# A change to a kernel

A Trainium2 kernel in Tile. Each change is traced through the code before it is run; then its result is given, and at the end why.

## The reference

~~~python
import numpy as np
import jax
import jax.numpy as jnp
def _softmax(x, axis=-1):
    return jax.nn.softmax(x, axis=axis)
def _gelu(x):
    return jax.nn.gelu(x, approximate=True)
def _silu(x):
    return jax.nn.silu(x)
def _sigmoid(x):
    return jax.nn.sigmoid(x)
def _layernorm(x, axis=-1, eps=1e-05):
    m = jnp.mean(x, axis=axis, keepdims=True)
    v = jnp.var(x, axis=axis, keepdims=True)
    return (x - m) / jnp.sqrt(v + eps)
def _scatter_add(tgt, idx, src, axis=0):
    return tgt.at[idx].add(src)
def _segment_sum(src, seg, n):
    return jax.ops.segment_sum(src, seg, n)
kernel_name = 'mk_gnn_resnorm_d1_gnn_r8_b42399'
def setup_inputs(seed: int=0):
    np.random.seed(seed)
    _w = jnp.asarray
    def _rec_inputs():
        import jax
        import jax.numpy as jnp
        _gk = jax.random.key(seed)
        x = -0.000202 + 1 * jax.random.normal(jax.random.fold_in(_gk, 1), (12500, 128), jnp.float32)
        _s = jax.random.randint(jax.random.fold_in(_gk, 2), (200000,), 0, 12500, jnp.int32)
        _d = jax.random.randint(jax.random.fold_in(_gk, 3), (200000,), 0, 12500, jnp.int32)
        _loop = jnp.arange(12500, dtype=jnp.int32)
        src = jnp.concatenate([_s, _d, _loop])
        dst = jnp.concatenate([_d, _s, _loop])
        _o = jnp.argsort(dst, stable=True)
        src = src[_o]
        dst = dst[_o]
        return (x, src, dst)
    x, src, dst = _rec_inputs()
    def _L0_gnn_setup():
        import jax, jax.numpy as jnp
        import numpy as np
        N_NODES = 6250
        N_EDGES = 100000
        IN_FEAT = 128
        OUT_FEAT = 128
        key = jax.random.key(seed)
        ks = jax.random.split(key, 9)
        s = 1.0 / np.sqrt(IN_FEAT)
        return {'x': jax.random.normal(ks[0], (N_NODES, IN_FEAT), dtype=jnp.float32), 'src': jax.random.randint(ks[1], (N_EDGES,), 0, N_NODES), 'dst': jax.random.randint(ks[2], (N_EDGES,), 0, N_NODES), 'W1': jax.random.uniform(ks[3], (IN_FEAT, OUT_FEAT), jnp.float32, -s, s), 'b1': jax.random.uniform(ks[4], (OUT_FEAT,), jnp.float32, -s, s), 'W2': jax.random.uniform(ks[5], (OUT_FEAT, 1), jnp.float32, -s, s), 'b2': jax.random.uniform(ks[6], (1,), jnp.float32, -s, s), 'W4': jax.random.uniform(ks[7], (IN_FEAT, OUT_FEAT), jnp.float32, -s, s), 'b4': jax.random.uniform(ks[8], (OUT_FEAT,), jnp.float32, -s, s)}
    _L0_gnn_all = _L0_gnn_setup()
    _L0_gnn_in = {k: v for k, v in _L0_gnn_all.items() if k in ('W1', 'b1', 'W2', 'b2', 'W4', 'b4')}
    del _L0_gnn_all
    return {'x': x, 'src': src, 'dst': dst, 'L0_gnn_W1': _L0_gnn_in['W1'], 'L0_gnn_b1': _L0_gnn_in['b1'], 'L0_gnn_W2': _L0_gnn_in['W2'], 'L0_gnn_b2': _L0_gnn_in['b2'], 'L0_gnn_W4': _L0_gnn_in['W4'], 'L0_gnn_b4': _L0_gnn_in['b4']}
def reference(x, src, dst, L0_gnn_W1, L0_gnn_b1, L0_gnn_W2, L0_gnn_b2, L0_gnn_W4, L0_gnn_b4):
    import jax
    import jax.numpy as jnp
    def _L0_gnn_ref(x, src, dst, W1, b1, W2, b2, W4, b4):
        import jax, jax.numpy as jnp
        import numpy as np
        N_NODES = 6250
        N_EDGES = 100000
        IN_FEAT = 128
        OUT_FEAT = 128
        n_nodes = x.shape[0]
        theta = x[dst] - x[src]
        w = jax.nn.sigmoid(jax.nn.relu(theta @ W1 + b1) @ W2 + b2)
        w_theta = w * theta
        agg = jax.ops.segment_sum(w_theta, dst, num_segments=n_nodes)
        indeg = jax.ops.segment_sum(jnp.ones((dst.shape[0], 1), x.dtype), dst, num_segments=n_nodes)
        return agg + indeg * (x @ W4 + b4)
    x = _layernorm(x + _L0_gnn_ref(x, src, dst, L0_gnn_W1, L0_gnn_b1, L0_gnn_W2, L0_gnn_b2, L0_gnn_W4, L0_gnn_b4), axis=-1)
    return x
_drawn_inputs = setup_inputs
def setup_inputs(seed=0):
    import zlib
    import numpy as np
    out = dict(_drawn_inputs(seed))
    spreads = {}
    factors = {'L0_gnn_b1': 26.638}
    for name, (base, spread) in spreads.items():
        noise = np.random.default_rng([zlib.crc32(name.encode()), seed]).standard_normal(out[name].shape)
        drawn = base * np.exp(spread * noise) if base else spread * noise
        out[name] = jnp.asarray(drawn.astype(out[name].dtype))
    for name, factor in factors.items():
        out[name] = (out[name] * factor).astype(out[name].dtype)
    return out
~~~

## The kernel

This version passes the check below. Parts that the changes do not touch are left out, as marked.

~~~python
from contextlib import ExitStack, contextmanager
import concourse.bass as bass
import concourse.tile as tile
from concourse import mybir
from concourse.bass import IndirectOffsetOnAxis, ds
from concourse.masks import make_identity
# ... lines 7 to 12 stand in the diff
OP = mybir.AluOpType
AX = mybir.AxisListType
SP = mybir.EngineType.SP
P = 128
D = 128
K = 8
BE = K * P
SUB = 2
WB = 96
SW = 41
AW = 130
G = 4
TC = 8
TG = 7
NZ = 9
AHEAD = 4
# ... lines 29 to 40 stand in the diff
EPS = 1e-5
@with_exitstack
def gnn_resnorm(
# ... lines 44 to 55 left out
):
    nc = tc.nc
    N = x.shape[0]
    E = src.shape[0]
    E1 = PLAIN * BE
    NS = PLAIN - (E1 - E) // CE
    NF = PLAIN + (E - E1) // CE
# ... lines 63 to 73 left out
    const = ctx.enter_context(tc.tile_pool(name="const", bufs=1))
    dram = ctx.enter_context(tc.tile_pool(name="dram", bufs=1, space=bass.MemoryType.DRAM))
    z = dram.tile([N, 2 * D], F32, name="z")
    ep = ctx.enter_context(tc.tile_pool(name="edges", bufs=1))
    pp = ctx.enter_context(tc.tile_pool(name="placed", bufs=2))
    sets = [(s0, min(P, NS - s0), min(P, NF - s0)) for s0 in range(PLAIN, NS, P)]
# ... lines 80 to 82 left out
    def set_of(s):
        s0 = 0 if s < PLAIN else PLAIN + (s - PLAIN) // P * P
# ... lines 85 to 90 left out
    def load(i):
        s0, n, full = sets[i]
        es = ep.tile([P, CE], I32, name="es")
# ... lines 94 to 122 left out
    ident = const.tile([P, P], F32, name="ident")
# ... lines 124 to 129 left out
    b4_r, b1_r, w2_r = rows["b4_r"], rows["b1_r"], rows["w2_r"]
    b2_c = const.tile([P, 1], F32, name="b2_c")
    nc.sync.dma_start(b2_c, bass.AP(tensor=b2.tensor, offset=b2.offset, ap=[[0, P], [1, 1]]))
    nc.sync.dma_start(wts[:, 1, :], W4)
    src_g = load_first(src, FIRST, MORE)
    dst_g = load_first(dst, FIRST, MORE)
# ... lines 136 to 139 left out
    iota_p = const.tile([P, 1], F32, name="iota_p")
    nc.gpsimd.iota(iota_p, pattern=[[0, 1]], base=0, channel_multiplier=1,
                   allow_small_or_imprecise_dtypes=True)
# ... lines 143 to 149 stand in the diff
    nc.vector.memset(ones_r, 1.0)
    cps = ctx.enter_context(tc.tile_pool(name="ps_c", bufs=1, space=bass.MemoryType.PSUM))
    fix = cps.tile([P, 512], F32, name="fix")
# ... lines 153 to 168 stand in the diff
            nc.vector.tensor_scalar(c, iota_p, float(n), v, op0=OP.is_ge, op1=OP.mult)
            return c
        ge = [at_least(f"ge{i}", i * SW) for i in range(4)]
# ... lines 172 to 177 left out
        nc.vector.memset(to, 1.0)
# ... lines 179 to 210 left out
        at = behind[WB:, 3 * SW:3 * SW + 3]
        nc.vector.tensor_scalar(at, lag[WB:, 3 * SW:3 * SW + 3], float(WB - 3 * SW), 4.25,
                                op0=OP.is_equal, op1=OP.mult)
        nc.vector.tensor_scalar(at, at, -4.0, None, op0=OP.add)
        place_w = const.tile([P, 1], F32, name="place_w")
        nc.vector.tensor_scalar(place_w, iota_p, -float(P), None, op0=OP.add)
        node_c = const.tile([P, 1], F32, name="node_c")
        nc.vector.tensor_scalar(node_c, iota_p, float(HT), None, op0=OP.mult)
        nc.vector.tensor_scalar(nid, iota_row[:, :HT], node_c, None, op0=OP.add)
        pair = const.tile([P, P // SUB], BF16, name="pair")
        nc.vector.tensor_add(pair, ident[:, 0::2], ident[:, 1::2])
        turn = []
        for h in range(SUB):
# ... lines 224 to 241 stand in the diff
    def tiles(s):
        return K if s < NF else KT
    def rows_of(s):
        if s < NH:
            t = zbuf[s // 2].rearrange("p k d -> p (k d)")[:, (s % 2) * BE:(s % 2 + 1) * BE]
# ... lines 247 to 250 left out
    def gather(s):
        (src_i, _, _), i = set_of(s)
        for k in range(tiles(s)):
# ... lines 254 to 257 left out
            at = (s * K + k) * 4 * len(chunks) // (NH * K) - 6
            if s < NH and 0 <= at < len(table_steps):
                waits.append((table_steps[at], mybir.DependencyClass.Sync))
# ... lines 261 to 264 left out
            gathers.append(ins)
    base_b = const.tile([1, NK], I32, name="base_b")
    base_f = const.tile([1, NS], F32, name="base_f")
    first_c = const.tile([P, NS], F32, name="first_c")
    base_c = const.tile([P, NK, SUB], F32, name="base_c")
    base_cs = base_c.rearrange("p b h -> p (b h)")
# ... lines 271 to 277 stand in the diff
        nc.vector.tensor_scalar(base_b[:, b0:b1_], base_r[:, c0:c1:SUB], float(N - WB), None,
                                op0=OP.min)
        nc.vector.tensor_copy(base_f[:, c0:c1], base_r[:, c0:c1])
        pb = ps.tile([P, G, P], F32, name="pw").rearrange("p g d -> p (g d)")[:, :c1 - c0]
        nc.tensor.matmul(pb, ones_r, base_f[:, c0:c1], start=True, stop=True)
        first = first_c[:, c0:c1]
        nc.vector.tensor_copy(first, pb)
        for h in range(SUB):
            nc.vector.tensor_scalar(base_c[:, b0:b1_, h], first[:, ::SUB],
                                    float(N - WB), None, op0=OP.min)
# ... lines 288 to 311 left out
    def first_turned(t, ps):
# ... lines 313 to 315 left out
        pt = ps.tile([P, G, P], F32, name="pw")[:, 0, :n]
# ... lines 317 to 320 left out
    def place_first_dst(s0, m, ps, t):
        pt = first_turned(t, ps)
        def spread_k(t):
            t = t[:, s0:s0 + m].rearrange("p (o s) -> p o s", o=1)
            return t.to_broadcast([P, K, m])
        o = const.tile([P, K, FIRST], F32, name="f_o")[:, :, :m]
        nc.vector.tensor_tensor(o, pt, spread_k(first_c), op=OP.subtract)
        r = const.tile([P, K, FIRST], F32, name="f_r")[:, :, :m]
        nc.vector.tensor_tensor(r, pt, spread_k(base_cs), op=OP.subtract)
        for j, t in ((1, r), (2, o)):
            nc.scalar.activation(placed[0][j][:, :, s0:s0 + m], t, AF.Copy)
        check(r, WB)
        check(o, SW)
# ... lines 334 to 340 stand in the diff
        v.tensor_scalar(c[:, 0:1], d0, -float(BIG), float(NOT * BIG), op0=OP.mult, op1=OP.add)
        v.tensor_scalar(c[:, 1:2], d0, -float(N - SW), 0.0, op0=OP.add, op1=OP.max)
        v.tensor_scalar(c[:, 1:2], c[:, 1:2], -float(NOT), None, op0=OP.add)
        v.tensor_scalar(c[:, 2:3], bb, float(N - WB), float(NOT), op0=OP.min, op1=OP.add)
# ... lines 345 to 353 stand in the diff
                               op0=OP.add, op1=OP.add)
        yield
        t = ep.tile([P, CE], F32, name="et")[:n]
        nc.scalar.activation(t, ed[:, :CE], AF.Identity, scale=float(BIG), bias=c[:, 0:1])
        C = CE // 3
        for j in range(3):
# ... lines 360 to 366 stand in the diff
            nc.scalar.activation(step, step, AF.Square, accum_out=b[:, 4 + j:5 + j])
            nc.scalar.activation(q, q, AF.Square, accum_out=b[:, 7 + j:8 + j])
            yield
        v.tensor_add(b[:, 4:5], b[:, 4:5], b[:, 5:6])
        v.tensor_add(b[:, 4:5], b[:, 4:5], b[:, 6:7])
        v.tensor_sub(b[:, 4:5], b[:, 4:5], c[:, 3:4])
        v.memset(b[:, 5:7], 0.0)
# ... lines 374 to 423 stand in the diff
            v.tensor_tensor_scan(count, out_, most[:n].to_broadcast([n, C]),
# ... lines 425 to 461 stand in the diff
        f = ep.tile([P, CE], F32, name="es")[:n]
        low = w.bitcast(U16).rearrange("p (e h) -> p e h", h=2)[:, :BE, 0]
        nc.scalar.activation(f[:, :BE], low, AF.Copy)
        yield
        for e, to in ((f, src_i), (t, rel)):
            for k0 in range(0, K, G):
                pt = ps.tile([P, G, P], F32, name="pw")
                for j in range(G):
                    nc.tensor.transpose(pt[:, j, :n], e[:, (k0 + j) * P:(k0 + j + 1) * P],
                                        ident[:n, :n])
                nc.scalar.activation(to[:, k0:k0 + G, :n], pt[:, :, :n], AF.Copy)
# ... lines 473 to 480 stand in the diff
    ) as ps_l:
        parts, blocks = {}, {}
# ... lines 483 to 488 stand in the diff
            xt = zbuf[NX + 3 + h // 2].rearrange("p k d -> p (k d)")
            xt = xt[:, h % 2 * BE:(h % 2 + 1) * BE].rearrange("p (t d) -> p t d", d=D)
            nc.scalar.dma_start(
                xt[:np_, :m, :], x[n0:n0 + np_ * m, :].rearrange("(p t) d -> p t d", t=m))
            return xt
        def table_chunk(c, xt):
            n0, np_, m = chunks[c]
            zt = zbuf[NX + c % 3]
            py = ps_h.tile([P, K, D], F32, name="ph")
            for g0 in range(0, m, G):
                g = min(G, m - g0)
                px = ps_l.tile([P, G, P], F32, name="pd" if g0 else "pw")
# ... lines 501 to 507 stand in the diff
                                          start=True, stop=True)
                table_steps.append(pe)
            dve = nc.vector.tensor_copy(zt[:np_, :m, :D], py[:np_, :m, :])
            act = nc.scalar.activation(zt[:np_, :m, D:], xt[:np_, :m, :], AF.Copy)
# ... lines 512 to 520 left out
        def load_block(b):
            base = nc.values_load(base_b[0:1, b:b + 1], engines=[SP], min_val=0, max_val=N - WB,
                                  skip_runtime_bounds_check_because="base_b is at most N - WB")
            xw = wp.tile([P, D], F32, name="xw", bufs=5)
            nc.sync.dma_start(xw[:WB], x[ds(base, WB), :])
            blocks[b] = {"base": base, "xw": xw}
            if b * SUB >= PLAIN:
                (_, _, rows_d), i = set_of(b * SUB)
                to_all = wp.tile([P, SUB, BE], BF16, name="to_all")
                nc.sync.dma_start(
# ... lines 531 to 543 stand in the diff
            nc.tensor.transpose(pw[:, :WB], d["xw"][:WB], ident[:WB, :WB])
            xwT = wp.tile([P, P], F32, name="xwT")
            nc.scalar.activation(xwT[:, :WB], pw[:, :WB], AF.Copy)
            pw = ps_l.tile([P, G, P], F32, name="pw")[:, :2, :]
            nc.tensor.matmul(pw[:WB], xwT[:, :WB], wts, start=True, stop=False)
            nc.tensor.matmul(pw[:WB, 1, :], ones_b[:, :WB], b4_3, start=False, stop=True)
            yu = yu_buf[b % len(yu_buf)]
            nc.scalar.activation(yu[:WB], pw[:WB], AF.Copy)
            d.update(u=yu[:, 1, :], yb=yu[:, 0, :])
            d["y3"] = part_y(b * SUB, SUB, d["yb"])
        def part_y(s, ns, yb):
            py = ps_l.tile([P, G, P], F32, name="pw")[:, :ns, :]
# ... lines 556 to 569 left out
        def one_hot(s, half):
# ... lines 571 to 574 left out
            if s < PLAIN:
                (_, _, off), i = set_of(s)
                pd = ps_l.tile([P, G, P], F32, name="pd")
                pd = pd.rearrange("p k e -> p (k e)").bitcast(BF16)
                pd = pd.rearrange("p (k e) -> p k e", e=P)[:, :G, :]
# ... lines 580 to 585 left out
            elif half == 0:
                n = tiles(s)
                b, h = divmod(s, SUB)
                at = blocks[b]["to_all"].rearrange("p h (k e) -> p h k e", e=P)
                gap = oh[:3 * SW, :n, :]
                nc.scalar.activation(gap, at[:3 * SW, h, :n, :], AF.Abs, bias=away[:3 * SW])
                nc.scalar.activation(gap, gap, AF.Relu, scale=-1.0, bias=1.0)
        def spread_y(s):
            d = parts[s]
            b, h = divmod(s, SUB)
            d["ph"] = ps_h.tile([P, K, D], F32, name="ph")
            for k in range(tiles(s) if s >= NH else 0):
                nc.tensor.matmul(d["ph"][:, k, :], d["oh"][:, k, :], blocks[b]["y3"][h],
                                 start=True, stop=True)
# ... lines 600 to 606 stand in the diff
        def both(s):
            d = parts[s]
            b, h = divmod(s, SUB)
            for k0 in range(0, K, G):
# ... lines 611 to 617 stand in the diff
                    nc.tensor.matmul(ph, d["oh"][:, k0 + j, :], blocks[b]["y3"][h],
                                     start=True, stop=False)
                    nc.tensor.matmul(ph, xT[:, j, :], wneg, start=False, stop=True)
        def weights(s):
            n = tiles(s)
# ... lines 623 to 629 stand in the diff
                nc.vector.scalar_tensor_tensor(
                    h, d["ph"], 0.0, w2_f.to_broadcast([P, K, D]), op0=OP.max, op1=OP.mult)
            else:
                ph = d["ph"][:, :n, :]
                nc.vector.tensor_sub(ph, ph, zs[:, :n, :D])
                nc.vector.scalar_tensor_tensor(
# ... lines 636 to 683 stand in the diff
            b, h = divmod(s, SUB)
            bd = blocks[b]
# ... lines 686 to 694 stand in the diff
                                        None, op0=OP.is_equal)
                terms.append((sh[:WB, :WB], carry[0][:WB]))
            for i, (one, w) in enumerate(terms):
                nc.tensor.matmul(pa, one, w, start=h == 0 and i == 0,
                                 stop=h == 1 and i == len(terms) - 1)
            if h:
                total(b)
        def total(b):
            d = blocks[b]
# ... lines 704 to 711 left out
        def normalize(b):
            d = blocks.pop(b)
            nc.vector.tensor_sub(own[:WB], own[:WB], d["a"][:WB, :D])
            if not batch:
                batch.append((wp.tile([P, LB, D], F32, name="v"),
                              wp.tile([P, LB, 2], F32, name="mv"), []))
            v, mv, of = batch[0]
# ... lines 719 to 726 left out
            if len(of) == LB or left < 3:
# ... lines 728 to 731 left out
                ready.extend((base, v[:WB, j, :], mv[:WB, j, 0:1], sd[:WB, j:j + 1])
                             for j, base in enumerate(of))
                batch.clear()
            for _ in range(min(1 if left >= 12 else 3, len(ready))):
                base, vb, mean, rstd = ready.pop(0)
                o = wp.tile([P, D], F32, name="o", bufs=3)
                nc.vector.tensor_scalar(o[:WB], vb, mean, rstd, op0=OP.subtract, op1=OP.mult)
                nc.sync.dma_start(out[ds(base, WB), :], o[:WB])
            assert left or not ready
        def fetch(b):
            if b < NK:
# ... lines 743 to 748 stand in the diff
            done.append(table_chunk(c, xts[c]))
        first = place_first_src(0, FIRST, ps_l, src_f)
        gathered = [0]
# ... lines 752 to 762 left out
        with after(done[1]):
            place_first_dst(0, FIRST, ps_l, dst_f)
            place_c, m12, m2, yu_buf, behind, ones_b, b4_3, hot_c = constants()
            place_w = hot_c[0]
# ... lines 767 to 775 left out
        with after(done[7]):
            bases(FIRST, NS, ps_l)
            check_bases()
            place_first_src(FIRST, MORE, ps_l, src_g)
            place_first_dst(FIRST, MORE, ps_l, dst_g)
        turns = {s0 - P + AHEAD: i for i, (s0, _, _) in enumerate(sets) if i}
        edges = {}
        with after(done[9]):
            window(0)
            for s in (0, 1):
                one_hot(s, 0)
# ... lines 787 to 804 stand in the diff
                fetch(b + 2)
                if b + 1 < NK:
                    window(b + 1)
            if s + AHEAD < NS:
                gather(s + AHEAD)
            if s >= NH and s + 2 < NS:
# ... lines 811 to 820 stand in the diff
                if s == NS - 1:
                    weighted.append(weigh(s))
            if s % SUB == 0 and b > 1:
                with after(weighted if s == NS else []):
                    normalize(b - 2)
            if s % SUB and b + 1 in hot_blocks:
# ... lines 827 to 829 left out
            if s + 2 < NS and tiles(s + 2) > G:
                one_hot(s + 2, 1)
            if s % SUB == 0 and b + 1 in hot_blocks:
# ... lines 833 to 843 stand in the diff
            normalize(NK - 1)
    bad_i = const.tile([P, 1], I32, name="bad_i")
    with tc.tile_pool(name="post_ps", bufs=1, space=bass.MemoryType.PSUM) as pps:
        one = const.tile([P, 1], F32, name="one")
        nc.vector.tensor_reduce(one, bad, AX.X, OP.max)
        pb = pps.tile([P, P], F32, name="pb2")
        nc.tensor.transpose(pb, one.to_broadcast([P, P]), ident)
        nc.vector.tensor_reduce(one, pb, AX.X, OP.max)
        nc.vector.tensor_scalar(bad_i, one, 0.0, None, op0=OP.is_gt)
# ... lines 853 to 855 left out
def any_dst(tc, x, out, src, dst, wneg, wts, b1, W2, b2_c, b4, b4_r, ident, iota_row, iota_p, eps_c):
    nc = tc.nc
    N = x.shape[0]
    E = src.shape[0]
    NT = -(-N // P)
    NF = N // P
    NR = (NT + 1) * P
    groups = [(t, min(TG, NF - t), P) for t in range(0, NF, TG)]
    if N % P:
        groups.append((NF, 1, N % P))
    with tc.tile_pool(name="g_dram", bufs=1, space=bass.MemoryType.DRAM) as dram:
        z = dram.tile([NR, 2 * D], F32, name="z")
        acc = dram.tile([NR, AW], F32, name="acc")
        with tc.tile_pool(name="g_pre", bufs=1) as ep:
# ... lines 870 to 879 left out
        with tc.tile_pool(name="g_tab", bufs=2) as tp, tc.tile_pool(
            name="g_tab_ps", bufs=2, space=bass.MemoryType.PSUM
        ) as tps:
            for t0, nt, n in groups:
                xs = tp.tile([P, TG, D], F32, name="gx")
# ... lines 885 to 890 left out
                for j in range(nt):
                    px = tps.tile([P, P], F32, name="gpx")
                    nc.tensor.transpose(px[:, :n], xs[:n, j, :], ident[:n, :n])
                    xT = tp.tile([P, P], F32, name="gxT")
# ... lines 895 to 899 left out
        with tc.tile_pool(name="gen1", bufs=1) as g1, tc.tile_pool(
            name="gen", bufs=2
        ) as gp, tc.tile_pool(name="gen_ps", bufs=2, space=bass.MemoryType.PSUM) as gps:
# ... lines 903 to 907 left out
            w2_r = g1.tile([P, D], F32, name="w2_r")
# ... lines 909 to 911 left out
            def block(e0, n_k, n_p):
# ... lines 913 to 921 left out
                for k, n in enumerate([n_p] * n_k):
# ... lines 923 to 931 left out
                    hs = gp.tile([P, D], F32, name="ghs")
                    lg = gp.tile([P, 1], F32, name="glg")
# ... lines 934 to 940 left out
                    pd = gps.tile([P, P], F32, name="gpd")
# ... lines 942 to 952 left out
                    nc.vector.scalar_tensor_tensor(
                        e[:n, :n], same[:n, :n], 1.0, lower[:n, :n], op0=OP.mult, op1=OP.mult,
                        accum_out=c[:n, 0:1])
# ... lines 956 to 958 left out
                    to = gp.tile([P, 1], I32, name="gto")
# ... lines 960 to 963 left out
            whole = E // BE * BE
# ... lines 965 to 970 left out
        with tc.tile_pool(name="g_fin", bufs=2) as fp, tc.tile_pool(
            name="g_fin_ps", bufs=2, space=bass.MemoryType.PSUM
        ) as fps:
            for t0, nt, n in groups:
                for j in range(nt):
# ... lines 976 to 978 left out
                    xs = fp.tile([P, D], F32, name="fx")
                    nc.sync.dma_start(xs[:n], x[r0:r0 + n, :])
                    px = fps.tile([P, P], F32, name="fpx")
                    nc.tensor.transpose(px[:, :n], xs[:n], ident[:n, :n])
                    xT = fp.tile([P, P], F32, name="fxT")
# ... lines 984 to 1007 left out
def kernel(**inputs):
# ... lines 1009 to 1013 left out
    for name in _INS:
        a = _np.ascontiguousarray(inputs[name])
        arrays[f"in_{name}_dram"] = a
        args.append(nc.dram_tensor(f"in_{name}_dram", a.shape, mybir.dt.from_np(a.dtype), kind="ExternalInput").ap())
    shape = tuple(inputs['x'].shape)
    args.append(nc.dram_tensor("out_0_dram", shape, F32, kind="ExternalOutput").ap())
# ... lines 1020 to 1023 left out
~~~

## The check

Each version is built for the chip and then run in the instruction-level simulator with its race detector on. The run must end, and the outputs must be finite and agree with the reference within bounds. A version can fail by a data race, a semaphore race, a deadlock, NaN or inf, wrong values, a read of memory that it has not written, or a refusal by the build. The simulator fills memory that was never written with NaN and refuses most reads of bytes that still belong to an earlier tile. Tile gives a tile its slot at its first write; tiles of one tag take their slots in the order in which the code first writes them, while other ready work may be reordered; a deadlock over slots is found when the kernel is built.

## Change 1, to the kernel above

~~~diff
--- before.py
+++ after.py
@@ -7,6 +7,7 @@
 from concourse._compat import with_exitstack
 F32 = mybir.dt.float32
 BF16 = mybir.dt.bfloat16
+F16 = mybir.dt.float16
 I32 = mybir.dt.int32
 U16 = mybir.dt.uint16
 AF = mybir.ActivationFunctionType
@@ -29,12 +30,14 @@
 LB = 6
 NH = 8
 FIRST = P // K
-MORE = 2
+MORE = 4
 PLAIN = FIRST + MORE
 HS = 64
+HR = 2
+HB = 8
 HT = 9
 HOT = P * HT
-CE = 1116
+CE = 1182
 PM = 31
 BIG = 1 << 16
 NOT = P
@@ -143,7 +146,8 @@
     lag = const.tile([P, P], F32, name="lag")
     nc.gpsimd.iota(lag, pattern=[[-1, P]], base=0, channel_multiplier=1,
                    allow_small_or_imprecise_dtypes=True)
-    wneg = const.tile([P, D], F32, name="wneg")
+    wni = const.tile([P, 2, D], F32, name="wni")
+    wneg = wni[:, 0, :]
     eps_c = const.tile([P, 1], F32, name="eps_c")
     nc.vector.memset(eps_c, EPS)
     ones_r = const.tile([1, P], F32, name="ones_r")
@@ -153,16 +157,17 @@
     iota_f = fix[:, :WB].rearrange("p (o m) -> p o m", o=1)
     own = fix[:, WB:WB + D]
     nid = fix[:, WB + D:WB + D + HT]
-    bits = fix[:, WB + D + HT:WB + D + HT + 186 + 64].bitcast(I32)
-    gate = fix[:, 512 - 3 * K:].rearrange("p (i k) -> p i k", k=K)
+    bits = fix[:, WB + D + HT:512 - 2 * K].bitcast(I32)
+    gate = fix[:, 512 - 2 * K:].rearrange("p (i k) -> p i k", k=K)
     w2_f = w2_r.rearrange("p (o m) -> p o m", o=1)
     YB = WB + 3
     oh_buf = [const.tile([P, K, P], BF16, name=f"oh{i}") for i in range(2)]
-    to = const.tile([P, P], F32, name="to")
+    to = const.tile([P, HR, P], F32, name="to")
     away = const.tile([P, 1], F32, name="away")
     def constants():
         nc.vector.tensor_copy(ident_b, ident)
         nc.vector.tensor_scalar_mul(wneg, wts[:, 0, :], -1.0)
+        nc.vector.tensor_copy(wni[:, 1, :], ident)
         nc.scalar.activation(fix[:, :WB], iota_row[:, :WB], AF.Copy)
         def at_least(name, n, v=1.0):
             c = const.tile([P, 1], F32, name=name)
@@ -224,18 +229,25 @@
             turn.append(const.tile([P, 1], F32, name=f"turn{h}"))
             nc.vector.tensor_reduce(turn[h], ident[:, h::2], AX.X, OP.add)
         most = const.tile([P, 1], F32, name="most")
-        nc.vector.memset(most, float(SW + HS))
+        nc.vector.memset(most, float(SW + HR * HS))
         apart = const.tile([P, PM], F32, name="apart")
         nc.vector.tensor_scalar(apart, iota_row[:, :PM], 2048.0, None, op0=OP.mult)
+        aparts = [apart]
+        for r in range(1, HR):
+            a = const.tile([P, PM], F32, name=f"apart{r}")
+            nc.vector.tensor_scalar(a, apart, -float(r * HOT), None, op0=OP.add)
+            aparts.append(a)
         return (place_c, m12, m2, yu_buf, behind, ones_b, b4_3,
-                (place_w, pair, turn, apart, most))
-    wx_buf = [const.tile([P, K, AW], F32, name=f"wx{i}") for i in range(3)]
+                (place_w, pair, turn, aparts, most))
+    wx_buf = [const.tile([P, K, AW], F32, name=f"wx{i}") for i in range(2)]
     for t in wx_buf:
         nc.vector.memset(t[:, :, D + 1:], 1.0)
-    wxh_buf = [const.tile([P, AW], F32, name=f"wxh{i}") for i in range(3)]
+    wxh_buf = [const.tile([P, HR, AW], F32, name=f"wxh{i}") for i in range(2)]
     for t in wxh_buf:
-        nc.vector.memset(t[:, D + 1:], 1.0)
-    hot_t = const.tile([P, HT, 2 * D], F32, name="hot_t")
+        nc.vector.memset(t[:, :, D + 1:], 1.0)
+    tabs = const.tile([P, HR, HT, 3, D], BF16, name="tabs")
+    xT_buf = [const.tile([P, G, P], F32, name=f"xT{i}") for i in range(HR)]
+    of_buf = const.tile([P, 2, HT // 3, HB * HS], BF16, name="of")
     hots = {}
     zbuf = [const.tile([P, K, 2 * D], F32, name=f"zbuf{i}") for i in range(NZ)]
     NX = NH // 2
@@ -271,7 +283,7 @@
     far = const.tile([P, NS], F32, name="far")
     step_c = const.tile([P, NK], F32, name="step_c")
     nc.vector.memset(step_c[:, 0:1], 0.0)
-    bad = const.tile([P, 12 + 13 * len(sets)], F32, name="bad")
+    bad = const.tile([P, 12 + 14 * len(sets)], F32, name="bad")
     nc.vector.memset(bad, 0.0)
     def bases(c0, c1, ps):
         b0, b1_ = c0 // SUB, c1 // SUB
@@ -334,7 +346,7 @@
     def place(i, ps, es, ed, bb):
         s0, n, full = sets[i]
         es, ed, bb = es[:n], ed[:n], bb[:n]
-        pair, turn, apart, most = hot_c[1:]
+        pair, turn, aparts, most = hot_c[1:]
         v = nc.vector
         c = ep.tile([P, 6], F32, name="col")[:n]
         d0, nxt = ed[:, 0:1], ed[:, CE:]
@@ -345,9 +357,9 @@
         v.tensor_sub(c[:, 2:3], d0, c[:, 2:3])
         v.tensor_sub(c[:, 3:4], nxt, d0)
         v.tensor_scalar(c[:, 5:6], c[:, 2:3], -float(P), None, op0=OP.add)
-        b = bad[:n, 12 + 13 * i:25 + 13 * i]
+        b = bad[:n, 12 + 14 * i:26 + 14 * i]
         v.tensor_scalar(b[:, 0:1], c[:, 3:4], -float(SW - 1), None, op0=OP.add)
-        v.tensor_scalar(b[:full, 1:2], c[:full, 3:4], -1.0, float(CE - BE - HS),
+        v.tensor_scalar(b[:full, 1:2], c[:full, 3:4], -1.0, float(CE - BE - HR * HS),
                         op0=OP.mult, op1=OP.add)
         v.tensor_scalar(b[:, 2:3], c[:, 2:3], -1.0, -float(NOT), op0=OP.mult, op1=OP.add)
         v.scalar_tensor_tensor(b[:full, 3:4], c[:full, 2:3], float(NOT - WB + 1), c[:full, 3:4],
@@ -360,7 +372,7 @@
             at = slice(j * C, (j + 1) * C)
             step = ps.tile([P, G, P], F32, name="pw").rearrange("p g d -> p (g d)")[:n, :C]
             v.tensor_sub(step, ed[:, j * C + 1:(j + 1) * C + 1], ed[:, at])
-            q = ep.tile([P, C], F32, name="eq")[:n]
+            q = ep.tile([P, P * G], F32, name="eq")[:n, :C]
             v.tensor_sub(q, es[:, at], ed[:, at])
             v.tensor_mul(q, q, step)
             v.scalar_tensor_tensor(t[:, at], step, 0.0, t[:, at], op0=OP.is_equal, op1=OP.mult)
@@ -374,50 +386,64 @@
         v.tensor_add(t, t, es)
         yield
         key = ep.tile([P, CE + 1], F32, name="ed")[:n, :CE]
-        v.tensor_tensor(
-            key.rearrange("p (a m) -> p a m", m=PM), t.rearrange("p (a m) -> p a m", m=PM),
-            apart[:n].rearrange("p (o m) -> p o m", o=1).to_broadcast([n, CE // PM, PM]), op=OP.add)
-        yield
-        v.scalar_tensor_tensor(key, es, float(HOT), key, op0=OP.is_lt, op1=OP.mult)
-        yield
-        top = ep.tile([P, HS], F32, name="top")[:n]
-        for j in range(0, HS, 8):
-            v.max(top[:, j:j + 8], key)
+        hi = ep.tile([P, HR, HS], F16, name="hi")[:n]
+        hd = ep.tile([P, HR, HS], BF16, name="hd")[:n]
+        hrel = pp.tile([P, HR, P // SUB], F32, name="hrel")
+        nb = -(-n // SUB)
+        for r in range(HR):
+            apart = aparts[r][:n]
+            whole = CE // PM * PM
+            v.tensor_tensor(
+                key[:, :whole].rearrange("p (a m) -> p a m", m=PM),
+                t[:, :whole].rearrange("p (a m) -> p a m", m=PM),
+                apart.rearrange("p (o m) -> p o m", o=1).to_broadcast([n, CE // PM, PM]), op=OP.add)
+            if whole < CE:
+                v.tensor_tensor(key[:, whole:], t[:, whole:], apart[:, :CE - whole], op=OP.add)
             yield
-            v.match_replace(key, top[:, j:j + 8], key, -1.0)
+            if r:
+                v.scalar_tensor_tensor(key, es, float(r * HOT), key, op0=OP.is_ge, op1=OP.mult)
+                yield
+            v.scalar_tensor_tensor(key, es, float((r + 1) * HOT), key, op0=OP.is_lt, op1=OP.mult)
             yield
-        v.tensor_scalar(b[:full, 12:13], top[:full, HS - 1:], -1.0, float(NOT * BIG),
-                        op0=OP.mult, op1=OP.add)
-        hs = ep.tile([P, CE // 3], I32, name="eq")[:n, :4 * HS].rearrange("p (a m) -> p a m", m=HS)
-        ti = hs[:, 3, :]
-        v.tensor_copy(ti, top)
-        v.tensor_scalar(hs[:, 0, :], ti, 2047, None, op0=OP.bitwise_and)
-        v.tensor_scalar(hs[:, 1, :], ti, BIG.bit_length() - 1, None, op0=OP.logical_shift_right)
-        hd = ep.tile([P, 2, HS], F32, name="hd")[:n]
-        v.tensor_copy(hd[:, 0, :], hs[:, 0, :])
-        v.tensor_scalar(hd[:, 1, :], hs[:, 1, :], c[:, 5:6], None, op0=OP.add)
-        hot_d = dram.tile([P, 2, HS], F32, name=f"hot_d{i}")
-        nc.sync.dma_start(hot_d[:n, :, :], hd)
-        hr = ep.tile([P, SUB * HS], BF16, name="hr")[:n]
-        for h in range(SUB):
-            v.tensor_scalar(hr[:, h * HS:(h + 1) * HS], hd[:, 1, :], turn[h][:n], None, op0=OP.mult)
-        nb = -(-n // SUB)
-        pt = ps.tile([P, G, P], F32, name="pw")[:, 0, :nb]
-        nc.tensor.matmul(pt, hr, pair[:n, :nb], start=True, stop=True)
-        hrel = pp.tile([P, P // SUB], F32, name="hrel")
-        nc.scalar.activation(hrel[:, :nb], pt, AF.Copy, bias=float(P))
-        hots[s0] = hot_d, hrel
-        yield
+            top = ep.tile([P, HS], F32, name="top")[:n]
+            for j in range(0, HS, 8):
+                v.max(top[:, j:j + 8], key)
+                yield
+                v.match_replace(key, top[:, j:j + 8], key, -1.0)
+                yield
+            v.scalar_tensor_tensor(t, key, 0.0, t, op0=OP.is_ge, op1=OP.mult)
+            v.tensor_scalar(b[:full, 12 + r:13 + r], top[:full, HS - 1:], -1.0, float(NOT * BIG),
+                            op0=OP.mult, op1=OP.add)
+            hs = ep.tile([P, P * G], I32, name="eq")[:n, :4 * HS]
+            hs = hs.rearrange("p (a m) -> p a m", m=HS)
+            ti = hs[:, 3, :]
+            v.tensor_copy(ti, top)
+            v.tensor_scalar(hs[:, 0, :], ti, 2047, None, op0=OP.bitwise_and)
+            v.tensor_scalar(hs[:, 1, :], ti, BIG.bit_length() - 1, None, op0=OP.logical_shift_right)
+            v.tensor_copy(hi[:, r, :], hs[:, 0, :])
+            v.tensor_scalar(hd[:, r, :], hs[:, 1, :], c[:, 5:6], None, op0=OP.add)
+            hr = ep.tile([P, SUB * HS], BF16, name="hr")[:n]
+            for h in range(SUB):
+                v.tensor_scalar(hr[:, h * HS:(h + 1) * HS], hd[:, r, :], turn[h][:n], None,
+                                op0=OP.mult)
+            pt = ps.tile([P, G, P], F32, name="pw")[:, 0, :nb]
+            nc.tensor.matmul(pt, hr, pair[:n, :nb], start=True, stop=True)
+            nc.scalar.activation(hrel[:, r, :nb], pt, AF.Copy, bias=float(P))
+            yield
+        hot_s = dram.tile([HR, P, HS], F16, name=f"hot_s{i}")
+        hot_r = dram.tile([P, HR, HS], BF16, name=f"hot_r{i}")
+        nc.sync.dma_start(hot_s[:, :n, :].rearrange("r p e -> p r e"), hi)
+        nc.sync.dma_start(hot_r[:n], hd)
+        hots[s0] = hot_s, hot_r, hrel, n
         w = ep.tile([P, CE], I32, name="ew")[:n]
         C = CE // 6
         for j in range(6):
             at = slice(j * C, (j + 1) * C)
             pw = ps.tile([P, G, P], F32, name="pw").rearrange("p g d -> p (g d)")[:n]
-            kept, count = pw[:, :C], pw[:, C:2 * C]
-            v.tensor_scalar(kept, t[:, at], float(NOT * BIG), None, op0=OP.is_ge)
-            q = ep.tile([P, 2 * C], F32, name="eq")[:n]
-            keep, out_ = q[:, :C], q[:, C:]
-            v.scalar_tensor_tensor(keep, key[:, at], 0.0, kept, op0=OP.is_ge, op1=OP.mult)
+            count = pw[:, :C]
+            q = ep.tile([P, P * G], F32, name="eq")[:n]
+            keep, out_ = q[:, :C], q[:, C:2 * C]
+            v.tensor_scalar(keep, t[:, at], float(NOT * BIG), None, op0=OP.is_ge)
             v.scalar_tensor_tensor(w[:, at], t[:, at], float((2 * NOT - 1) * BIG), keep,
                                    op0=OP.min, op1=OP.mult)
             v.tensor_scalar(out_, keep, -1.0, 1.0, op0=OP.mult, op1=OP.add)
@@ -425,37 +451,45 @@
                                  c[:, 4:5] if j else 0.0, op0=OP.add, op1=OP.min)
             v.tensor_copy(c[:, 4:5], count[:, C - 1:])
             move = out_.bitcast(I32)
-            v.scalar_tensor_tensor(move, count, float(BIG << 8), keep, op0=OP.mult, op1=OP.mult)
-            v.tensor_tensor(w[:, at], w[:, at], move, op=OP.bitwise_or)
+            v.scalar_tensor_tensor(move, count, -128.0, keep, op0=OP.add, op1=OP.mult)
+            v.scalar_tensor_tensor(w[:, at], move, 24, w[:, at], op0=OP.logical_shift_left,
+                                   op1=OP.bitwise_or)
             yield
         v.tensor_sub(b[:full, 10:11], c[:full, 4:5], c[:full, 3:4])
-        v.tensor_scalar(b[:full, 10:11], b[:full, 10:11], -float(HS), None, op0=OP.add)
+        v.tensor_scalar(b[:full, 10:11], b[:full, 10:11], -float(HR * HS), None, op0=OP.add)
         v.tensor_scalar(b[:full, 11:12], b[:full, 10:11], -1.0, None, op0=OP.mult)
-        C = CE // 6
-        for r in range((SW + HS).bit_length()):
+        R = (SW + HR * HS).bit_length()
+        assert R == 8
+        for r in range(R):
             u = ep.tile([P, CE], I32, name="ew" if r % 2 else "et")[:n]
             m = 1 << r
+            C = bits.shape[1] - m
             for c0 in range(0, CE, C):
                 c2 = min(c0 + C + m, CE)
                 c1 = c2 - m
                 bit = bits[:n, :c2 - c0]
-                v.tensor_scalar(bit, w[:, c0:c2], 7 - r, 31,
-                                op0=OP.logical_shift_left, op1=OP.arith_shift_right)
+                if r < R - 1:
+                    v.tensor_scalar(bit, w[:, c0:c2], 7 - r, 31,
+                                    op0=OP.logical_shift_left, op1=OP.arith_shift_right)
+                else:
+                    v.tensor_scalar(bit, w[:, c0:c2], 0, -1, op0=OP.is_gt, op1=OP.mult)
                 v.scalar_tensor_tensor(u[:, c0:c2], bit, -1, w[:, c0:c2],
                                        op0=OP.bitwise_xor, op1=OP.bitwise_and)
                 v.copy_predicated(u[:, c0:c1].bitcast(F32), bit[:, m:m + c1 - c0],
                                   w[:, c0 + m:c1 + m].bitcast(F32))
                 yield
+                if c2 == CE:
+                    break
             w = u
         to = ep.tile([P, CE + 1], I32, name="ed")[:n, :BE]
         v.tensor_scalar(to, w[:, :BE], BIG.bit_length() - 1, 2 * NOT - 1,
                         op0=OP.logical_shift_right, op1=OP.bitwise_and)
-        off = ep.tile([P, BE], BF16, name="off")
+        off = ep.tile([P, P * G], F32, name="eq").bitcast(BF16)
         nc.scalar.activation(off[:n], to, AF.Identity, bias=c[:, 1:2])
         rows_d = dram.tile([P, BE], BF16, name=f"off_d{i}")
         nc.sync.dma_start(rows_d[:n, :], off[:n])
         yield
-        t = ep.tile([P, CE], F32, name="ew")[:n]
+        t = ep.tile([P, CE], F32, name="et")[:n]
         nc.scalar.activation(t[:, :BE], to, AF.Identity, bias=c[:, 2:3])
         src_i = pp.tile([P, K, P], I32, name="src_i")
         rel = pp.tile([P, K, P], BF16, name="rel")
@@ -473,8 +507,6 @@
                 yield
         placed[s0] = src_i, rel, rows_d
     with tc.manual_schedule(engines={SP}), tc.tile_pool(name="work", bufs=2) as wp, tc.tile_pool(
-        name="tab", bufs=2
-    ) as tp, tc.tile_pool(
         name="ps_h", bufs=2, space=bass.MemoryType.PSUM
     ) as ps_h, tc.tile_pool(
         name="ps_l", bufs=1, space=bass.MemoryType.PSUM
@@ -483,6 +515,10 @@
         carry = [None]
         batch = []
         ready = []
+        xTs = []
+        def next_xT():
+            xTs.append(xT_buf[len(xTs) % len(xT_buf)])
+            return xTs[-1]
         def table_load(c):
             n0, np_, m = chunks[c]
             h = c % 4
@@ -501,7 +537,7 @@
                 for j in range(g):
                     pe = nc.tensor.transpose(px[:, j, :np_], xt[:np_, g0 + j, :], ident[:np_, :np_])
                 table_steps.append(pe)
-                xT = tp.tile([P, G, P], F32, name="txT")
+                xT = next_xT()
                 nc.scalar.activation(xT[:, :g, :np_], px[:, :g, :np_], AF.Copy)
                 for j in range(g):
                     pe = nc.tensor.matmul(py[:np_, g0 + j, :], xT[:, j, :np_], wts[:, 0, :],
@@ -531,13 +567,21 @@
                     to_all.rearrange("p h e -> p (h e)"),
                     rows_d[i:i + SUB, :].rearrange("(o h) e -> o (h e)", o=1).to_broadcast([P, SUB * BE]))
                 blocks[b]["to_all"] = to_all
-                (hot_d, _), j = hot_set(b)
-                hot_all = wp.tile([P, SUB, 2, HS], F32, name="hot_all")
+                (hot_s, hot_r, _, n), _ = hot_set(b)
+                hot_rel = wp.tile([P, SUB, HR, HS], BF16, name="hot_rel")
                 nc.sync.dma_start(
-                    hot_all.rearrange("p h a e -> p (h a e)"),
-                    hot_d[i:i + SUB, :, :].rearrange("(o h) a e -> o (h a e)", o=1).to_broadcast(
-                        [P, SUB * 2 * HS]))
-                blocks[b]["hot_all"] = hot_all
+                    hot_rel.rearrange("p h r e -> p (h r e)"),
+                    hot_r[i:i + SUB].rearrange("(o h) r e -> o (h r e)", o=1).to_broadcast(
+                        [P, SUB * HR * HS]))
+                blocks[b]["hot_rel"] = hot_rel
+                for r in range(HR):
+                    i0, m = hot_batch(r, i, n)
+                    if i == i0:
+                        t = hot_src[r] = wp.tile([P, HB * HS], F16, name=f"hot_src{r}", bufs=1)
+                        nc.sync.dma_start(
+                            t[:, :m * HS],
+                            hot_s[r, i:i + m, :].rearrange("(o p) e -> o (p e)", o=1).to_broadcast(
+                                [P, m * HS]))
         def window(b):
             d = blocks[b]
             pw = ps_l.tile([P, G, P], F32, name="pw")[:, 0, :]
@@ -600,7 +644,7 @@
         def one_hot_w(s):
             n = tiles(s)
             (_, rel, _), i = set_of(s)
-            ow = wp.tile([P, K, WB], F32, name="ow", bufs=3)[:, :n, :]
+            ow = wp.tile([P, K, WB], F32, name="ow", bufs=2)[:, :n, :]
             nc.vector.tensor_tensor(ow, iota_f.to_broadcast([P, n, WB]),
                                     rel[:, :n, i:i + 1].to_broadcast([P, n, WB]), op=OP.is_equal)
             parts[s]["ow"] = ow
@@ -611,7 +655,7 @@
                 px = ps_l.tile([P, G, P], F32, name="pw")
                 for j in range(G):
                     nc.tensor.transpose(px[:, j, :], rows_of(s)[:, k0 + j, :], ident)
-                xT = tp.tile([P, G, P], F32, name="txT")
+                xT = next_xT()
                 nc.scalar.activation(xT, px, AF.Copy)
                 for j in range(G):
                     ph = d["ph"][:, k0 + j, :]
@@ -623,7 +667,7 @@
             d = parts[s]
             zs = rows_of(s)
             xs = zs if s < NH else zs[:, :, D:]
-            wx = wx_buf[s % 3]
+            wx = wx_buf[s % 2]
             h = d["ph"]
             if s < NH:
                 both(s)
@@ -636,48 +680,90 @@
                     h[:, :n, :], ph, 0.0, w2_f.to_broadcast([P, n, D]), op0=OP.max, op1=OP.mult)
             lg = wp.tile([P, K], F32, name="lg")
             summed = nc.vector.tensor_reduce(lg[:, :n], h[:, :n, :], AX.X, OP.add)
-            nc.scalar.activation(gate[:, s % 3, :n], lg[:, :n], AF.Sigmoid, bias=b2_c)
+            nc.scalar.activation(gate[:, s % 2, :n], lg[:, :n], AF.Sigmoid, bias=b2_c)
             nc.scalar.activation(wx[:, :n, D], lg[:, :n], AF.Sigmoid, bias=b2_c)
             return summed
         def weigh(s):
             n = tiles(s)
             zs = rows_of(s)
             xs = zs if s < NH else zs[:, :, D:]
-            w = gate[:, s % 3, :n].rearrange("p (k e) -> p k e", e=1)
-            return nc.vector.tensor_tensor(wx_buf[s % 3][:, :n, :D], xs[:, :n, :],
+            w = gate[:, s % 2, :n].rearrange("p (k e) -> p k e", e=1)
+            return nc.vector.tensor_tensor(wx_buf[s % 2][:, :n, :D], xs[:, :n, :],
                                            w.to_broadcast([P, n, D]), op=OP.mult)
         def hot_set(b):
             s0 = PLAIN + (b * SUB - PLAIN) // P * P
             return hots[s0], (b * SUB - s0) // SUB
+        def hot_batch(r, i, n):
+            lead = r * HB // HR
+            i0 = (i + lead) // HB * HB - lead
+            return max(i0, 0), min(i0 + HB, n) - max(i0, 0)
+        def tables():
+            xs = of_buf.rearrange("p a t e -> p (a t e)").bitcast(F32)[:, :HT * D]
+            xs = xs.rearrange("p (t d) -> p t d", d=D)
+            for r in range(HR):
+                nc.sync.dma_start(
+                    xs, x[r * HOT:(r + 1) * HOT, :].rearrange("(p t) d -> p t d", t=HT))
+                for c in range(3):
+                    nc.scalar.activation(tabs[:, r, :, c, :], xs, AF.Copy)
+                    if c < 2:
+                        nc.vector.tensor_sub(xs, xs, tabs[:, r, :, c, :])
+        def hot_fetch(b, groups):
+            (_, _, _, n), j = hot_set(b)
+            for r in reversed(range(HR)):
+                i0, m = hot_batch(r, j * SUB, n)
+                if i0 != j * SUB:
+                    continue
+                w = m * HS
+                at_once = (0, 1, 2) if 0 in groups else ()
+                for g in at_once if j == 0 and r else groups:
+                    if g == 0:
+                        hot_x[r] = ps_l.tile([P, G, P], F32, name="pd").rearrange("p g e -> p (g e)")
+                    of = of_buf[:, g % 2, :, :w]
+                    T = HT // 3
+                    nc.vector.tensor_tensor(
+                        of, hot_src[r][:, :w].rearrange("p (o e) -> p o e", o=1).to_broadcast([P, T, w]),
+                        nid[:, g * T:(g + 1) * T].rearrange("p (t e) -> p t e", e=1).to_broadcast(
+                            [P, T, w]), op=OP.is_equal)
+                    for t in range(T):
+                        for c in range(3):
+                            nc.tensor.matmul(
+                                hot_x[r][:, :w], tabs[:, r, g * T + t, c, :], of[:, t, :],
+                                start=g == 0 and t == 0 and c == 0,
+                                stop=g == 2 and t == T - 1 and c == 2)
+                    if g == 2:
+                        nc.scalar.activation(
+                            xT_buf[r].rearrange("p g e -> p (g e)")[:, :w], hot_x[r][:, :w], AF.Copy)
         def hot_one_hot(b):
-            d = blocks[b]
-            at = d["hot_all"].rearrange("p h (o a) e -> p o a h e", o=1)
-            d["of"] = wp.tile([P, HT, P], F32, name="of", bufs=1)
-            nc.vector.tensor_tensor(
-                d["of"].rearrange("p t (h e) -> p t h e", e=HS),
-                at[:, :, 0, :, :].to_broadcast([P, HT, SUB, HS]),
-                nid.rearrange("p (t o e) -> p t o e", o=1, e=1).to_broadcast([P, HT, SUB, HS]),
-                op=OP.is_equal)
-            nc.vector.tensor_scalar(to[:WB].rearrange("p (h e) -> p h e", e=HS), at[:WB, 0, 1, :, :],
+            at = blocks[b]["hot_rel"].rearrange("p h r e -> p r h e")
+            nc.vector.tensor_scalar(to[:WB].rearrange("p r (h e) -> p r h e", e=HS), at[:WB],
                                     place_w[:WB], None, op0=OP.is_equal)
         def hot_rows(b):
             d = blocks[b]
-            d["px"] = ps_l.tile([P, G, P], F32, name="pd")[:, :2, :]
-            for t in range(HT):
-                nc.tensor.matmul(d["px"], d["of"][:, t, :], hot_t[:, t, :], start=t == 0, stop=False)
-            nc.tensor.matmul(d["px"][:, 0, :], to[:YB], d["yb"][:YB], start=False, stop=True)
+            (_, _, _, n), j = hot_set(b)
+            px = ps_l.tile([P, G, P], F32, name="pd").rearrange("p (r a) e -> p r a e", a=2)
+            d["px"] = px
+            for r in range(HR):
+                i0, _ = hot_batch(r, j * SUB, n)
+                xT = xT_buf[r][:, (j * SUB - i0) // SUB, :]
+                nc.tensor.matmul(px[:, r], xT, wni, start=True, stop=False)
+                nc.tensor.matmul(px[:, r, 0, :], to[:YB, r, :], d["yb"][:YB], start=False, stop=True)
         def hot_weights(b):
-            (_, hrel), j = hot_set(b)
+            (_, _, hrel, _), j = hot_set(b)
             d = blocks[b]
             wx = d["wxh"] = wxh_buf[b % len(wxh_buf)]
-            h = wp.tile([P, D], F32, name="hh", bufs=1)
-            lg = wp.tile([P, 1], F32, name="lgh")
-            nc.vector.scalar_tensor_tensor(
-                h, d["px"][:, 0, :], 0.0, w2_r, op0=OP.max, op1=OP.mult, accum_out=lg)
-            nc.scalar.activation(wx[:, D:D + 1], lg, AF.Sigmoid, bias=b2_c)
-            nc.scalar.activation(wx[:, :D], d["px"][:, 1, :], AF.Copy, scale=wx[:, D:D + 1])
-            d["owh"] = wp.tile([P, WB], F32, name="owh", bufs=3)
-            nc.vector.tensor_scalar(d["owh"], fix[:, :WB], hrel[:, j:j + 1], None, op0=OP.is_equal)
+            lg = wp.tile([P, HR], F32, name="lgh")
+            for r in range(HR):
+                h = wp.tile([P, D], F32, name="hh", bufs=1)
+                nc.vector.scalar_tensor_tensor(
+                    h, d["px"][:, r, 0, :], 0.0, w2_r, op0=OP.max, op1=OP.mult,
+                    accum_out=lg[:, r:r + 1])
+            nc.scalar.activation(wx[:, :, D], lg, AF.Sigmoid, bias=b2_c)
+            for r in range(HR):
+                nc.scalar.activation(wx[:, r, :D], d["px"][:, r, 1, :], AF.Copy,
+                                     scale=wx[:, r, D:D + 1])
+            d["owh"] = wp.tile([P, HR, WB], F32, name="owh")
+            nc.vector.tensor_tensor(d["owh"], iota_f.to_broadcast([P, HR, WB]),
+                                    hrel[:, :, j:j + 1].to_broadcast([P, HR, WB]), op=OP.is_equal)
         def add_up(s):
             n = tiles(s)
             d = parts.pop(s)
@@ -686,9 +772,9 @@
             if h == 0:
                 bd["pa"] = ps_l.tile([P, AW], F32, name="pa")
             pa = bd["pa"][:WB]
-            terms = [(d["ow"][:, k, :], wx_buf[s % 3][:, k, :]) for k in range(n)]
+            terms = [(d["ow"][:, k, :], wx_buf[s % 2][:, k, :]) for k in range(n)]
             if h and b in hot_blocks:
-                terms.append((bd["owh"], bd["wxh"]))
+                terms.extend((bd["owh"][:, r, :], bd["wxh"][:, r, :]) for r in range(HR))
             if h and carry[0] is not None:
                 sh = wp.tile([P, P], F32, name="sh")
                 nc.vector.tensor_scalar(sh[:WB, :WB], lag[:WB, :WB], step_c[:WB, b:b + 1],
@@ -743,6 +829,7 @@
                 load_block(b)
         hot_blocks = range(PLAIN // SUB, NK)
         xts, done = [], []
+        hot_src, hot_x = {}, {}
         def chunk():
             c = len(done)
             xts.extend(table_load(i) for i in range(len(xts), min(c + 3, len(chunks))))
@@ -787,18 +874,16 @@
                 one_hot(s, 1)
                 if s == 0:
                     spread_y(0)
-        for s in range(NS + 2):
+        for s in range(NS + 1):
             if s in turns:
                 edges[s + 3] = turns[s], load(turns[s])
             if s in edges:
                 i, loaded = edges.pop(s)
                 steps = place(i, ps_l, *loaded)
             if s == NH:
-                nc.sync.dma_start(
-                    hot_t, z[:HOT, :].rearrange("(p t) d -> p t d", t=HT))
-                nc.scalar.activation(hot_t[:, :, :D], hot_t[:, :, :D], AF.Copy, scale=-1.0)
+                tables()
             if s % 2 == 0 or s < PLAIN - 3:
-                for _ in range(4 if s < PLAIN - 4 else 1):
+                for _ in range(5 if s < PLAIN - 4 else 1):
                     next(steps, None)
             b = s // SUB
             if s % SUB == 0:
@@ -811,10 +896,8 @@
                 one_hot(s + 2, 0)
             if s + 1 < NS:
                 spread_y(s + 1)
-            if s < NS - 1:
+            if s < NS:
                 one_hot_w(s)
-            if s == NS - 2:
-                one_hot_w(s + 1)
             if s < NS:
                 summed = weights(s)
                 weighted = [summed]
@@ -833,11 +916,14 @@
                 hot_one_hot(b + 1)
             if s < NS - 1:
                 weigh(s)
-            if s > 1:
+            if s > 0:
                 with after(weighted if s >= NS else []):
-                    add_up(s - 2)
+                    add_up(s - 1)
             if s % SUB == 0 and b + 1 in hot_blocks:
+                hot_fetch(b + 1, (2,))
                 hot_rows(b + 1)
+            if s % SUB and b + 2 in hot_blocks:
+                hot_fetch(b + 2, (0, 1))
             if s % 2 and s > PLAIN - 3:
                 next(steps, None)
         with after(weighted):
~~~

### Trace

1. Hunks in order.
   - Constants: `F16`, `MORE = 4`, `HR = 2`, `HB = 8`, `CE = 1182`.
   - `wneg` becomes half of `wni`. In `fix`, `bits` and `gate` are re-cut. `to` gains an `HR` axis. `most` and `aparts` change.
   - `wx_buf` goes from 3 to 2 and `wxh_buf` to 2 with `HR`. `hot_t` is replaced by `tabs`; `xT_buf` and `of_buf` are new.
   - `place`: 14 `bad` columns, two hot passes, an 8-bit move count, tags `eq`/`et` reused, `hot_s`/`hot_r` in DRAM.
   - `tp` goes, replaced by `next_xT`. `load_block` loads `hot_rel` and `hot_src{r}`.
   - `ow` bufs 2, `s % 2` indices, `tables`, `hot_fetch`, new `hot_rows`/`hot_weights`.
   - Main loop: NS+1 trips, `add_up(s - 1)`, five steps per trip while `s < PLAIN - 4`.

2. Sizes. N=12500, E=412500, PLAIN=20, E1=20480. NS = 20+332 = 352 and NF = 351. The sets are s0=20 (128), 148 (128), 276 (76, full 75). NS is even.

3. `fix`. `bits` runs from 96+128+9=233 to 496, so 263 columns; `gate` is 496..511, two rows of 8. With `s % 2` no index passes the end. `nid` (224..232) stays clear.

4. Slices. CE//3=394 and 2*(CE//6)=394 fit the 512 columns of `eq`. `whole`=38*31=1178, and the other four columns take `apart[:, :4]`. `off` is 512 fp32 seen as 1024 bf16, equal to BE.

5. Hot passes. For r=1 the key is t+2048m-1152, masked to es in [1152, 2304). The low part is below 1152 and apart at most 61440, so the sum stays under BIG. Taken entries become -1, and `v.scalar_tensor_tensor(t, key, 0.0, t, op0=OP.is_ge, op1=OP.mult)` zeroes them in t. Keys masked to 0 pass is_ge. F16 holds indices below 1152 exactly, and the small negative integers of `hd` are exact in BF16.

6. Move count. Up to 41+128=169, eight bits. `move` is count-128 for kept entries, shifted by 24: the low seven bits are those of count, and the sign is set when count is below 128. Rounds 0..6 use the bits directly; round 7 uses `OP.is_gt`, true only for a kept word with count of at least 128. Removed words are 0 and give false. The extraction `>>16 & 255` drops the top byte.

7. Does the F32 view of a word matter? Kept words have bit 23 set. A count of 127 gives top byte 0xFF, so exponent 255: a NaN pattern passes through `copy_predicated`. The old limit of 105 never made one. A full row ends near 158 to 168, so such words do occur. The instruction is a predicated move with F32 on both sides, so no conversion changes the bits, and the results are read as integers. `is_gt` reads int32. The words are data in flight and reach no float arithmetic. The Trainium skill does not say how a predicated copy treats a NaN pattern; this stays an open risk, E if every instruction's output is tested for NaN.

8. Round chunks. For m=128, C=135 and c0=0..945; the last c2=1182 and c1=1054. Each chunk rewrites the overlap from c1 with the same base value plus the moves, and `if c2 == CE: break` ends it. Tags: r=7 ends in `ew`, so the new `t` on `et` does not touch the live `w`.

9. Does `place` finish in time? Yields: 1+3+1, then 19+20, then 6, then 30+6+8=44, then 1+1+4: 100, so 101 calls. Before `fetch(10)` at s=16 the loop gives 16*5+1=81, leaving 20 for the left-out lines. The old code needed 79 calls and had 14*4+1=57, so its lead-in gives at least 22. Later sets start at s=27 and give 118 calls by s=144. This closes.

10. Batches. r=0 starts at i=0,8,..; r=1 at 0 (m=4), 4, 12,... The last set has r=0 at 72 with m=4 and r=1 at 68 with m=8. Could `hot_src[r]` be replaced before its use? It is loaded at even s of block b for b+2; groups 0 and 1 run at odd s, group 2 at the next even s. Starts of one r are at least two blocks apart, so `hot_fetch(b + 1, (2,))` never meets a newer start. With bufs=1 the reload follows the last reader in code order.

11. PSUM tag `pd`. At s=17, `one_hot(19, 1)` takes `pd` before `hot_fetch(10, (0, 1))`. At s=18, group 2 and the ACT copy finish before `hot_rows(10)` takes `pd`. For j=0, r=1 runs all three groups first and then r=0 opens its own tile, so no two open tiles wait on one slot.

12. `hot_rows`. r=1's start clears written-bits of the bank, as the Trainium skill (PSUM) states, but r=0's group has already stopped, and its data stays. `to[:YB, r]` rows 96..98 come from `memset(to, 1.0)`; `d["yb"]` from `window(b + 1)` in the same trip. `wni` gives -xW1 and x, matching the old `hot_t`.

13. `xT_buf`. `next_xT` serves table chunks and `both` only for s<8; hot writes start at s=17. A batch's xT is replaced only at the next start, ahead of that block's `hot_rows`. `of_buf` holds 1536 fp32 against the 1152 used by `tables()`; three bf16 terms rebuild fp32 closely.

14. Operands. `of` compares SBUF F16 with PSUM `nid`, and `owh` has PSUM `iota_f` with SBUF `hrel`: one PSUM input each, as the Trainium skill (PSUM) requires. The matmul has 512 columns, one bank.

15. Shorter pipeline. `wx_buf[s % 2]` is rewritten at s after `add_up(s - 2)` at s-1. `ow` and `owh` with two slots follow the same order. `wxh_buf[(b+2)%2]` is written at odd s of b+1, after block b's sum at even s. `normalize(b - 2)` at s=2b follows `total(b - 2)` at 2b-2. At s=352 `add_up(351)` precedes `normalize(175)`.

16. Space. Main growth: `tabs` 13824 against `hot_t` 9216, `of_buf` 6144 against 4608, `hot_src` 2048. Savings: `wx` 4160, `ow` 3072, `off` 2048, `hot_all` 1024. The total cannot be formed from the printed lines.

17. Weighing. No ordering fault was found. The riskiest new access is `xT_buf[r]` living across blocks, closed by the `s < NH` limit on `both` and by `hot_fetch` preceding `hot_rows`. What remains is the NaN pattern of step 7 (E) and the unseen space total (H), neither shown to fail. The forecast is a pass, with that reserve.

Verdict before the run: it passes the check (chance of passing: 62 in 100).

### Result

The version produced NaN or inf.

~~~text
NonfiniteError: ew_1227 has 559 nan elements, 1.666865458015267%
~~~

## Trying a fix

Step 7 found it: 559 / 0.01666865 is 33536, or 128 rows by the 262 columns of an m=1 chunk. `ew_1227` is therefore likely the F32 view read by round 0's `v.copy_predicated`. The count bits must sit where no reachable count fills the exponent.

~~~diff
--- before.py
+++ after.py
@@ -452,7 +452,10 @@
             v.tensor_copy(c[:, 4:5], count[:, C - 1:])
             move = out_.bitcast(I32)
-            v.scalar_tensor_tensor(move, count, -128.0, keep, op0=OP.add, op1=OP.mult)
-            v.scalar_tensor_tensor(w[:, at], move, 24, w[:, at], op0=OP.logical_shift_left,
+            v.scalar_tensor_tensor(move, count, 1.0, keep, op0=OP.mult, op1=OP.mult)
+            v.scalar_tensor_tensor(w[:, at], move, 31, w[:, at], op0=OP.logical_shift_left,
                                    op1=OP.bitwise_or)
+            v.tensor_scalar(move, move, 1, 24, op0=OP.logical_shift_right,
+                            op1=OP.logical_shift_left)
+            v.tensor_tensor(w[:, at], w[:, at], move, op=OP.bitwise_or)
             yield
         v.tensor_sub(b[:full, 10:11], c[:full, 4:5], c[:full, 3:4])
@@ -469,9 +472,6 @@
                 c1 = c2 - m
                 bit = bits[:n, :c2 - c0]
-                if r < R - 1:
-                    v.tensor_scalar(bit, w[:, c0:c2], 7 - r, 31,
-                                    op0=OP.logical_shift_left, op1=OP.arith_shift_right)
-                else:
-                    v.tensor_scalar(bit, w[:, c0:c2], 0, -1, op0=OP.is_gt, op1=OP.mult)
+                v.tensor_scalar(bit, w[:, c0:c2], (R - r) % R, 31,
+                                op0=OP.logical_shift_left, op1=OP.arith_shift_right)
                 v.scalar_tensor_tensor(u[:, c0:c2], bit, -1, w[:, c0:c2],
                                        op0=OP.bitwise_xor, op1=OP.bitwise_and)
~~~

Bit 0 of the count goes to the sign and bits 1 to 7 to bits 24 to 30, so an exponent of 255 needs a count of at least 254, while the cap is 169. Bit 23 stays set, so no word is subnormal. A left shift by (8 - r) % 8 brings each round's bit to the sign. The new risks are a shift by 0 and a set sign. No tile is added; faults later in the hot path may still show, so a pass is likely but not sure. Chance of passing: 70 in 100.

The patched version passed the check.

The run confirms the new count layout; with the full check passed, no second fault shows, though nothing was run on a chip. The patch cures the fault, adds no ordering wait and gives up nothing of the change, at two more vector instructions per piece. "a set sign" is no new risk: -128.0 already made it for counts below 128. "must sit" is too strong: a copy view other than F32 was untried.

## Why change 1 failed

The rule that decides the case comes from the message: this check fails a NaN pattern in an fp32 operand that a vector instruction reads, even one that is only moved. On a chip (not run) an fp32 move that keeps bits would be harmless; no run here shows whether `v.copy_predicated` keeps a NaN pattern there, so the patch is shown only to remove what this check refuses. Before the change the limit `SW + HS` = 105 kept the count below 127, so no word under the `bitcast(F32)` of `v.copy_predicated` could reach exponent 255.

The trace in hindsight. Step 7 reached the mechanism and then played it down to an open risk: "The words are data in flight and reach no float arithmetic". It assumed that only arithmetic counts, and its reserve asked only whether "every instruction's output is tested". The fp32 view of the source stands in the code, and the message points to that source: among the rounds only round 0 moves 262 columns, and its target is on `et`, not `ew`.

Step 7 had also noted that a full row ends near 158 to 168 removals. Such a row passes 127 on the way, so NaN was near certain wherever a kept word stands between the 127th and the 128th removal. Step 17 reduced this to "neither shown to fail", and it named `xT_buf[r]` as the riskiest new access, where the widened count under the F32 view was.

Step 6 is right about the sign and the low bits but tested the byte only as an integer. The space reserve in step 17 (H) did not materialise: the patched version leaves the allocations alone and passes.

To carry over. When packed integer words pass through an instruction under an fp32 view, and a change alters which values a field in the exponent bits can take, enumerate the field's values for exponent 255. This check objects to such an operand even when it is only copied.
